# A change to a kernel

A Trainium2 kernel in raw Bass. Each change is traced through the code before it is run; then its result is given, and at the end why.

## The inputs

From the reference program:

~~~python
kernel_name = 'mk_gnn_preln_d2_gnn_r16_b816f7'
~~~

The reference program's inputs, by name, type and shape:

~~~text
x: float32 [6250, 128]
src: int32 [206250]
dst: int32 [206250]
L0_gnn_W_enc: float32 [128, 128]
L0_gnn_b_enc: float32 [128]
L0_gnn_msg_W1: float32 [2, 128, 256]
L0_gnn_msg_b1: float32 [2, 128]
L0_gnn_msg_W2: float32 [2, 128, 128]
L0_gnn_msg_b2: float32 [2, 128]
L0_gnn_upd_W: float32 [2, 128, 256]
L0_gnn_upd_b: float32 [2, 128]
L0_gnn_ln_g: float32 [2, 128]
L0_gnn_ln_b: float32 [2, 128]
L0_gnn_W_out: float32 [128, 128]
L0_gnn_b_out: float32 [128]
L1_gnn_Wl: float32 [3, 128, 128]
L1_gnn_bl: float32 [3, 128]
L1_gnn_Wr: float32 [3, 128, 128]
~~~

## The kernel

This version passes the check below. Parts that the changes do not touch are left out, as marked.

~~~python
from contextlib import ExitStack
import concourse.bass as bass
from concourse import mybir
F32 = mybir.dt.float32
BF16 = mybir.dt.bfloat16
F16 = mybir.dt.float16
I32 = mybir.dt.int32
U8 = mybir.dt.uint8
F32R = mybir.dt.float32r
ALU = mybir.AluOpType
ACT = mybir.ActivationFunctionType
AX = mybir.AxisListType.X
N = 6250
E = 206250
D = 128
P = 125
# ... lines 17 to 19 left out
L0 = 2
L1 = 3
# ... lines 22 to 27 left out
LP = 2
# ... lines 29 to 33 left out
BODY = 2 * NT // GROUP
# ... lines 35 to 75 left out
ENC, MSG, UPD_H, UPD_M, OUT, LIN_L, LIN_R = 0, 1, 5, 7, 9, 10, 13
NW = 16
CONSTANTS = 31
B_1, B_UPD, B_OUT, B_LIN = 0, 2, 4, 5
NB = 8
# ... lines 81 to 83 left out
PB = 5
TB = 10
NB_LOOPS = NT // TB
assert NB_LOOPS * TB == NT and TB % 2 == 0 and TB % PB == 0
# ... lines 88 to 93 stand in the diff
    def now(self):
        return self.base + self.k if self.i is None else self.i * self.per + (self.base + self.k)
    def did(self, ins):
        ins.then_inc(self.sem, 1)
# ... lines 98 to 101 left out
    def last(self):
# ... lines 103 to 108 left out
def build(nc, x, src, dst, W_enc, b_enc, msg_W1, msg_b1, msg_W2, msg_b2, upd_W, upd_b, ln_g, ln_b,
          W_out, b_out, Wl, bl, Wr, out):
    with ExitStack() as ctx:
        def sb(name, shape, dt=F32):
            return ctx.enter_context(nc.sbuf_tensor(name, shape, dt))
        def sem(name):
            return ctx.enter_context(nc.semaphore(name))
# ... lines 116 to 126 left out
        H = Hs[:, 1:NT + 1, :]
        AGGf = sb("AGGf", [128, (NT + 1) * W])
        AGGs = AGGf[0:P, :].rearrange("p (t d) -> p t d", d=W)
        AGG = AGGs[:, 1:NT + 1, :]
# ... lines 131 to 135 left out
        TABR = tabr[0:P, :].rearrange("p (t c d) -> p t c d", t=NT, c=2)
# ... lines 137 to 139 left out
        TABL = tabf[0:P, 0:NT * LP * D // 2].bitcast(F16).rearrange("p (t c d) -> p t c d", t=NT, c=LP)
# ... lines 141 to 144 left out
        HT = Hf.rearrange("p (t d) -> p t d", d=D)[:, 1:NT + 1, 0:P]
        X = tabf[0:P, NT * 2 * D:NT * 3 * D].rearrange("p (t d) -> p t d", d=D)
        XT = tabf[:, NT * 2 * D:NT * 3 * D].rearrange("p (t d) -> p t d", d=D)[:, :, 0:P]
        wT = sb("wT", [D, NW, D])
        wM = sb("wM", [D, L0, D])
        bias = sb("bias", [P, NB, D])
# ... lines 151 to 154 left out
        ident = sb("ident", [128, 128])
        before = sb("before", [P, P])
# ... lines 157 to 199 left out
        STAGE_WORDS = PB * 2 * D * 4 + 4 * 128
        arena_at = (nc.sbuf_base + 31) // 32 * 32
        arena = sb("arena", [128, arena_words])
        kept_words = KEPT * 126 // 2
        KEPT_END = (STAGE_WORDS + KEPT_BUFFERS * kept_words + 7) // 8 * 8
# ... lines 205 to 207 left out
        def carver(memory, words):
            at = [0]
            def carve(shape, dt=F32):
                n = 1
                for k in shape[1:]:
                    n *= k
                size = (n + 1) // 2 if dt in (BF16, F16) else n
                a = memory[0:shape[0], at[0]:at[0] + size]
                at[0] += size
                assert at[0] <= words, (at[0], words)
                if dt != F32:
                    a = a.bitcast(dt)[:, 0:n]
                dims = " ".join(f"d{k}" for k in range(1, len(shape)))
                return a.rearrange(f"p ({dims}) -> p {dims}", **{f"d{k}": shape[k] for k in range(1, len(shape))})
            return carve
        carve = carver(tabf[:, 0:(NW + L0) * D], (NW + L0) * D)
# ... lines 224 to 226 left out
        bound, linear_bound = bounds[:, 0:L0], bounds[:, L0]
        raised = carve([128, L0, D])
        lifted = carve([128, L0, D])
        power = carve([128, L0, D])
# ... lines 231 to 240 stand in the diff
        srci = carve([P, ET], I32)
        dsti = carve([P, ET], I32)
        sidx = carve([P, 2], I32)
        didx = carve([P, 2], I32)
# ... lines 245 to 248 left out
        earlier = carve([P, 2, P])
# ... lines 250 to 252 left out
        part = carve([P, 2, 2, D])
        msum = carve([P, 2, W])
        msg = carve([P, 2, W])
        carve = carver(arena, arena_words)
# ... lines 257 to 261 left out
        carve = carver(arena[:, STAGE_WORDS:], arena_words - STAGE_WORDS)
# ... lines 263 to 266 left out
        carve = carver(tabf[:, NT * 2 * D:2 * half], 2 * half - NT * 2 * D)
# ... lines 268 to 270 left out
        carve = carver(arena, arena_words)
# ... lines 272 to 274 left out
        kept = [arena[:, STAGE_WORDS + n * kept_words:STAGE_WORDS + (n + 1) * kept_words].bitcast(F16) for n in range(KEPT_BUFFERS)]
        carve = carver(Hf, NT * D)
# ... lines 277 to 279 left out
        carve = carver(AGGf, NT * W)
# ... lines 281 to 285 left out
        carve = carver(tabf[:, (NW + L0) * D:half], half - (NW + L0) * D)
        from_slots = carve([128, RG, NT, KS], BF16)
        ovint = carve([128, RG, PAIRED], I32)
        carve = carver(Hf, NT * D)
        dstl = carve([P, ET], I32)
        samp = carve([P, NT])
        carve = carver(AGGf, NT * W)
        less = carve([P, NT, RG * (NT + 2)], BF16)
        carve = carver(arena, arena_words)
# ... lines 295 to 335 left out
        psum = ctx.enter_context(nc.psum_tensor("psum", [128, 8, 512], F32))
        bank = [psum[:, k, :] for k in range(8)]
# ... lines 338 to 341 left out
        psT = [bank[0], bank[1]]
        psO = bank[2:2 + PB]
        psD = [bank[4], bank[5]]
        psM = [bank[6], bank[7]]
        psAT, psZ, psNT, psAB = bank[0:2], bank[2:4], bank[4:6], bank[6:8]
# ... lines 347 to 361 left out
        s_lin = sem("linear_weights_scaled")
        m_aT = sem("aggregate_turned")
        m_aTc = sem("aggregate_turned_copied")
# ... lines 365 to 367 left out
        m_zs = sem("update_summed")
# ... lines 369 to 372 left out
        m_h = sem("hidden_turned_copied")
# ... lines 374 to 376 left out
        m_self = sem("self_message_ready")
        m_hi = sem("halves_high_ready")
        m_low = sem("halves_low_ready")
        p_in = sem("root_bias_added")
        p_turn = sem("linear_input_turned")
        p_copy = sem("linear_input_copied")
        p_prod = sem("linear_products_ready")
        p_rows = sem("linear_table_rows_copied")
        p_root = sem("linear_root_part_ready")
# ... lines 386 to 390 left out
        s_tab = sem("linear_table_ready")
        s_agg = sem("aggregate_ready")
# ... lines 393 to 397 left out
        g_rows = [[sem(f"general_rows_gathered{k}_{u}") for u in range(2)] for k in range(L0 + L1 - 1)]
# ... lines 399 to 405 left out
        g_add = [[sem(f"general_sums_added{k}_{u}") for u in range(2)] for k in range((L0 + L1 + 1) // 2)]
# ... lines 407 to 451 left out
        l_list = sem("linear_slots_loaded")
# ... lines 453 to 484 left out
        def edge_sp(sp, k, miss):
            with sp.If(miss < 1):
                cells_sp(sp, k) if k < L0 else linear_sp(sp, k - L0)
            with sp.If(miss > 0):
                general_sp(sp, k)
                if k == L0 + L1 - 1:
                    sp.wait_ge(s_agg, L0 + L1)
# ... lines 492 to 523 left out
        def sort_sp(sp, load_weights):
# ... lines 525 to 533 left out
            for part in range(2):
                sp.wait_ge(o_read, part + 1)
# ... lines 536 to 547 left out
        def sort_pool(pool, prepare_weights, scale_weights):
            step = Steps(pool, o_pool)
            def starts(m, v):
# ... lines 551 to 562 left out
                pool.tensor_tensor(f[2], f[0], f[1], ALU.subtract).then_inc(o_kj, 1)
# ... lines 564 to 680 left out
        def sort_act(act, prepare_weights):
            def totals(n, u, starting=False):
# ... lines 683 to 685 left out
                act.copy(rtot[:, u], psTot[:, 0:RG * NT].rearrange("p (g c) -> p g c", g=RG)).then_inc(o_totc, 1)
            def copy_ranks(n, u, starting=False):
                for h in range(2):
# ... lines 689 to 691 left out
                    act.copy(ranks_bf[:, u, 2 * h:2 * h + 2], psRank[:, 2 * h:2 * h + 2]).then_inc(o_rkc, 1)
            def store(m, v, at, tiles, stored):
# ... lines 694 to 699 left out
                act.copy(XT[:, tiles, :], psTurn[:, 256:512].rearrange("k (w p) -> k w p", w=2)[:, :, 0:P]).then_inc(o_ST, 1)
# ... lines 701 to 704 left out
            def keep_slots(n, u, tile, turned):
# ... lines 706 to 711 left out
                act.copy(Sb[:, u, :, 0:KS, :], view[:, :, 0:2 * KW].rearrange("p g (a k) -> p a k g", a=2)[:, :, 0:KS, :]).then_inc(o_S, 1)
# ... lines 713 to 746 left out
            act.activation(bounds.rearrange("p l d -> p (l d)"), bank[0][:, 0:(L0 + 1) * D], ACT.Sqrt, bias=eps[:], scale=512.0).then_inc(s_root, 1)
# ... lines 748 to 752 left out
            act.activation(unscale[:], bank[1][:, 0:L0], ACT.Copy, scale=2.0 ** -TOP).then_inc(s_undo, 1)
# ... lines 754 to 758 left out
        def sort_dve(dve, input_step):
# ... lines 760 to 847 left out
            def pick_and_find(m, n, v, w, tiles, starting):
                def product(u):
                    return step.did(dve.tensor_tensor(pairs(prod), pairs(one_cell[:, u]),
                                                      pairs(ranks_bf[:, u].rearrange("p g (k c) -> p (g k) c", c=NT)), ALU.mult))
# ... lines 852 to 994 left out
        def before_it(i, k, pos, buffers, extra=0):
            at = pos % BODY
            last = at - buffers if at >= buffers else max(q for q in range(BODY) if q % buffers == at) - BODY
# ... lines 998 to 1028 left out
        def cells_sp(sp, l):
            def lists(kk, w, half, at, free):
# ... lines 1031 to 1033 left out
                for a, rows in ((0, 128), (1, CP * GW)):
                    sp.dma_start(slist[w][half][a][0:rows, 0:(k1 - k0) * RG * CELL], slots_dram[a][at, k0:k1, :]
                                 .rearrange("o k e -> o (k e)").to_broadcast([rows, (k1 - k0) * RG * CELL])).then_inc(f_list[w][half], 16)
# ... lines 1037 to 1042 left out
            for w in range(2):
                if w and l == 0:
                    sp.wait_ge(s_h, 1 + NB_LOOPS)
                for half in range(2):
                    lists(2 * l, w, half, slice(1 + w, 2 + w), LEAD + l * (4 * NT + 1))
            for c in range(NB_LOOPS):
                sp.wait_ge(m_low, l * DUOS + (c + 1) * PER)
# ... lines 1050 to 1059 left out
            for h in range(2):
# ... lines 1061 to 1066 left out
                def pair(i):
# ... lines 1068 to 1112 left out
        def cells_pe(pe, l):
            for h in range(2):
                kk = 2 * l + h
                n, ks = VISIT[h], HALVES[h]
                def gather(i, pos):
# ... lines 1118 to 1126 left out
                    part = part_of(at)
# ... lines 1128 to 1167 left out
        def cells_act(act, l):
            def own_rows(half, u, loaded, free):
# ... lines 1170 to 1172 left out
                act.copy(cur[0:CP * GW, half], stack_in[u]).then_inc(f_cur[half], 1)
            act.wait_ge(m_self, (l + 1) * DUOS)
# ... lines 1175 to 1191 left out
        def cells_dve(dve, l):
            for h in range(2):
# ... lines 1194 to 1203 left out
                def by_slot(i, w, tile, half):
# ... lines 1205 to 1209 left out
                    dve.tensor_tensor(toE[half][:, 0:count], col1[:, 0:GW].rearrange("p (o u e) -> p o u e", o=1, u=1).to_broadcast(grid),
                                      to_slots[:, :, at, k0:k0 + count].rearrange("p g o k -> p (o k) g").rearrange("p k (g e) -> p k g e", e=1)
                                      .to_broadcast(grid), ALU.is_equal).then_inc(f_toE, 1)
# ... lines 1213 to 1216 left out
                if h == 0:
                    dve.wait_ge(m_self, (l + 1) * DUOS)
# ... lines 1219 to 1236 left out
            dve.sem_inc(s_agg, 1)
# ... lines 1238 to 1267 left out
        def widen(eng, copy, i, l, q):
# ... lines 1269 to 1273 left out
            copy(cells_r[:, q % UNIT_RING], held.rearrange("p (c e) -> p c e", c=UNIT)).then_inc(l_cast[e], 1)
# ... lines 1275 to 1305 left out
        def linear_pe(pe, l):
# ... lines 1307 to 1346 left out
            if l:
                pe.wait_ge(s_tab, (l + 1) * NB_LOOPS)
# ... lines 1349 to 1372 left out
        def counts_dve(dve, l):
# ... lines 1374 to 1405 left out
            if l:
# ... lines 1407 to 1417 left out
                dve.sem_inc(s_agg, 1)
# ... lines 1419 to 1433 left out
            dve.sem_inc(s_agg, 1)
        def general_sp(sp, k):
            if k < L0:
                sp.wait_ge(m_low, (k + 1) * DUOS)
            else:
                sp.wait_ge(s_tab, (k - L0 + 1) * NB_LOOPS)
# ... lines 1440 to 1452 left out
            else:
                sp.wait_ge(h_rows, 32 * NB_LOOPS * (k + 1 - L0))
                sp.dma_start(nodes_dram.rearrange("(t p) d -> p t d", p=P), H).then_inc(g_zero, 16)
# ... lines 1456 to 1488 left out
        def general_pe(pe, k):
            done = 2 * PAIRS * k + 2
            with pe.Fori(0, PAIRS) as i:
                for u in range(2):
                    pe.wait_ge(g_drep, i * 2 + (u - 1 + done))
                    pe.wait_ge(g_same, i * 2 + done)
                    pe.transpose(psD[u][0:P, 0:P], drep[:, u, :], ident[0:P, 0:P]).then_inc(g_dT, 1)
# ... lines 1496 to 1500 left out
        def norm_act(act):
            act.wait_ge(s_var, 1)
            act.activation(std[:], var[:], ACT.Sqrt, bias=eps[0:P]).then_inc(s_std, 1)
        def general_act(act, k):
            done = 2 * PAIRS * k + 2
            with act.Fori(0, PAIRS) as i:
                for u in range(2):
                    act.wait_ge(g_sum, i * 2 + (u + 1 + done))
                    act.wait_ge(g_add[k // 2][u], i * 16 + added(k))
                    act.copy(msum[:, u, :], psM[u][0:P, 0:W]).then_inc(g_cp, 1)
        def input_variance_dve(dve, step):
            even, odd = stats[:, :, 0:3], stats[:, :, 3:6]
            step.last()
            a = step.did(dve.tensor_tensor(mean[:], even[:, :, 1], odd[:, :, 1], ALU.add))
            b = step.did(dve.tensor_tensor(sq[:], even[:, :, 1], odd[:, :, 1], ALU.subtract))
# ... lines 1516 to 1523 left out
        def duo(q):
            return slice(2 * q, 2 * q + 2)
        def block_of(c):
            return slice(c * TB, (c + 1) * TB)
        def reused(eng, s, value):
            if value > 0:
                eng.wait_ge(s, value)
        def update_pe(pe, l, q):
            pe.wait_ge(m_aTc, l * DUOS + q + 1)
            reused(pe, m_zs, l * DUOS + q - 1)
            for w in range(2):
                to = psZ[q % 2][0:P, w * D:(w + 1) * D]
                pe.matmul(to, HT[:, 2 * q + w, :], wT[:, UPD_H + l, :], start=True, stop=False)
                m = pe.matmul(to, aT[:, q % 2, w, 0:P], wM[:, l, :], start=False, stop=True)
            m.then_inc(m_z, 1)
        def turn_pe(pe, l, q):
            pe.wait_ge(m_n, (l + 1) * DUOS + q + 1)
            reused(pe, m_h, l * DUOS + q - 1)
            for w in range(2):
                m = pe.transpose(psNT[q % 2][:, w * D:w * D + P], AGG[:, 2 * q + w, 0:D], ident[0:P, 0:P])
            m.then_inc(m_nT, 1)
        def halves_pe(pe, l, q):
            if l:
                pe.wait_ge(m_h, (l - 1) * DUOS + q + 1)
            else:
                pe.wait_ge(s_h, q // PER + 2)
            reused(pe, m_raw, l * DUOS + q - 1)
            for w in range(2):
                m = pe.matmul(psAB[q % 2][0:P, w * 2 * D:(w + 1) * 2 * D], HT[:, 2 * q + w, :],
                              wT[:, MSG + 2 * l:MSG + 2 * l + 2, :].rearrange("k w d -> k (w d)"), start=True, stop=True)
            m.then_inc(m_ab, 1)
        def out_pe(pe, q):
            pe.wait_ge(m_h, (L0 - 1) * DUOS + q + 1)
            pe.wait_ge(m_raw, L0 * DUOS + q - 1)
            for w in range(2):
                m = pe.matmul(psAB[q % 2][0:P, w * D:(w + 1) * D], HT[:, 2 * q + w, :], wT[:, OUT, :], start=True, stop=True)
            m.then_inc(m_ab, 1)
        def first_pe(pe):
            pe.wait_ge(o_ST, SORTS)
            pe.wait_ge(s_scaled, 2 * L0)
            pe.wait_ge(s_wM, L0)
# ... lines 1565 to 1572 stand in the diff
                    reused(pe, m_aTc, l * DUOS + q - 1)
                    for w in range(2):
                        m = pe.transpose(psAT[q % 2][:, w * D:w * D + P], AGG[:, 2 * q + w, 0:D], ident[0:P, 0:P])
                    m.then_inc(m_aT, 1)
                if 0 <= p < DUOS:
                    update_pe(pe, l, p)
                if 0 <= p - TURN < DUOS:
                    turn_pe(pe, l, p - TURN)
                if 0 <= p - MULT < DUOS:
                    if l + 1 < L0:
# ... lines 1583 to 1588 stand in the diff
        def self_act(act, l, q):
            act.wait_ge(m_sum, l * DUOS + q + 1)
            for w in range(2):
                t = 2 * q + w
                a = act.activation(AGG[:, t, 0:D], selfm[:, q % 3, w, :], ACT.Relu, scale=selfs[0:P, t + 1:t + 2])
            a.then_inc(m_self, 1)
        def split_act(act, l, p):
            if 0 <= p - SPLIT < DUOS:
                high_act(act, l, p - SPLIT)
                self_act(act, l, p - SPLIT)
        def first_act(act):
            act.wait_ge(o_move, 48 * RG)
            act.wait_ge(s_h, 1 + NB_LOOPS)
            for p in range(MULT, DUOS + SPLIT):
                split_act(act, 0, p)
        def std_act(act, c, n):
            act.wait_ge(s_var, n + 2)
            at = block_of(c)
            act.activation(std[:, at], var[:, at], ACT.Sqrt, bias=eps[0:P], scale=1.0 / D).then_inc(s_std, 1)
# ... lines 1608 to 1614 stand in the diff
                    reused(act, m_z, l * DUOS + q - 1)
                    act.copy(aT[:, q % 2, :, 0:P], psAT[q % 2][:, 0:2 * D].rearrange("k (w p) -> k w p", w=2)[:, :, 0:P]).then_inc(m_aTc, 1)
                if 0 <= p < DUOS and p % PER == PER - 1:
                    std_act(act, p // PER, norm_at(l, 0, p // PER))
                x = p - MULT
                if last and 0 <= x < DUOS and x % PER == PER - 1:
                    std_act(act, x // PER, norm_at(l, 1, x // PER))
                if 0 <= p - PER < DUOS:
                    q = p - PER
                    act.wait_ge(m_rs, norm_at(l, 0, q // PER) + 1)
                    for w in range(2):
                        t = 2 * q + w
                        a = act.activation(AGG[:, t, 0:D], AGG[:, t, 0:D], ACT.Identity, bias=shift[:, t:t + 1], scale=rstd[:, t:t + 1])
                    a.then_inc(m_n, 1)
                if 0 <= p - TURN < DUOS:
                    q = p - TURN
                    act.wait_ge(m_nT, l * DUOS + q + 1)
                    act.activation(HT[:, duo(q), :], psNT[q % 2][:, 0:2 * D].rearrange("k (w p) -> k w p", w=2)[:, :, 0:P], ACT.Identity,
                                   bias=cols[:, C_B + l:C_B + l + 1], scale=cols[:, C_G + l:C_G + l + 1]).then_inc(m_h, 1)
                if not last:
                    split_act(act, l + 1, p)
                    continue
                if 0 <= p - TABLE < DUOS:
                    q = p - TABLE
                    act.wait_ge(m_rs, norm_at(l, 1, q // PER) + 1)
                    for w in range(2):
# ... lines 1641 to 1646 stand in the diff
            order = sorted([(c * PER + PER - 1, 0, c) for c in range(NB_LOOPS)] + [(c * PER + PER - 1 + MULT, 1, c) for c in range(NB_LOOPS)])
            return l * NB_LOOPS + [o[1:] for o in order].index((second, c))
        def statistics_dve(dve, step, c, value):
            at = block_of(c)
            even, odd = stats[:, at, 0:3], stats[:, at, 3:6]
            dve.wait_ge(m_bn, value)
            a = step.did(dve.tensor_tensor(sq[:, at], even[:, :, 1], odd[:, :, 1], ALU.subtract))
# ... lines 1654 to 1665 left out
        def split_dve(dve, l, p):
            if 0 <= p - MULT < DUOS:
                q = p - MULT
                done = l * DUOS + q
                dve.wait_ge(m_ab, done + 1)
                reused(dve, m_hi, done - 2)
                reused(dve, m_low, done - 2)
                dve.tensor_tensor(raws[:, q % 3].rearrange("p t n d -> p t (n d)"), psAB[q % 2][0:P, :].rearrange("p (t e) -> p t e", t=2),
                                  abias[:, l:l + 1].rearrange("p o n d -> p o (n d)").to_broadcast([P, 2, 2 * D]), ALU.add).then_inc(m_raw, 1)
                dve.wait_ge(m_raw, done + 1)
                reused(dve, m_self, done - 2)
                dve.tensor_tensor(selfm[:, q % 3], raws[:, q % 3, :, 0, :], raws[:, q % 3, :, 1, :], ALU.add).then_inc(m_sum, 1)
        def first_dve(dve):
            dve.wait_ge(s_pset, CONSTANTS + L0 + 2)
            dve.tensor_copy(AGG[:, :, D], selfs[0:P, 1:NT + 1])
            dve.wait_ge(s_root, 1)
            dve.tensor_reduce(reach[:, 0:1], linear_bound, AX, ALU.max)
            for p in range(MULT, DUOS + MULT):
                split_dve(dve, 0, p)
        def between_dve(dve, step, l):
            last = l + 1 == L0
            if l == 0:
                dve.wait_ge(s_agg, 1)
                dve.tensor_copy(degc[:], AGG[:, :, D]).then_inc(m_deg, 1)
                dve.wait_ge(m_deg, 1)
                dve.tensor_copy(AGG[:, :, D], selfs[0:P, 1:NT + 1])
# ... lines 1692 to 1695 left out
                step.last()
                step.did(dve.tensor_tensor(reach[:, 2:3], reach[:, 0:1], reach[:, 1:2], ALU.add))
                step.last()
                step.did(dve.tensor_tensor(reach[:, 3:4], reach[:, 2:3], reach[:, 1:2], ALU.subtract))
                step.last()
                step.did(dve.tensor_scalar(reach[:, 4:5], reach[:, 3:4].bitcast(I32), -1.0, float((254 + TOP) << 23), ALU.mult, ALU.add))
                step.did(dve.tensor_scalar(reach[:, 5:6], reach[:, 3:4], 2.0 ** -TOP, None, ALU.mult))
                step.last()
                step.did(dve.tensor_copy(reachi[:], reach[:, 4:5]))
# ... lines 1705 to 1711 stand in the diff
                    dve.wait_ge(m_spread, 2 * (l * DUOS + p + 1))
                    dve.tensor_tensor(AGG[:, duo(p), 0:D], psZ[p % 2][0:P, 0:2 * D].rearrange("p (t d) -> p t d", t=2), spread[:, p % 3], ALU.add
                                      ).then_inc(m_zs, 1)
                if last and 0 <= x < DUOS:
                    dve.wait_ge(m_ab, L0 * DUOS + x + 1)
                    dve.wait_ge(m_low, L0 * DUOS + x + 1)
                    dve.tensor_tensor(X[:, duo(x), :], X[:, duo(x), :], psAB[x % 2][0:P, 0:2 * D].rearrange("p (t d) -> p t d", t=2), ALU.add
                                      ).then_inc(m_raw, 1)
                if p < DUOS:
                    dve.wait_ge(m_zs, l * DUOS + p + 1)
                    for w in range(2):
                        o = dve.bn_stats(stats[:, 2 * p + w, :], AGG[:, 2 * p + w, 0:D])
                    o.then_inc(m_bn, 1)
                if last and 0 <= x < DUOS:
                    dve.wait_ge(m_raw, L0 * DUOS + x + 1)
                    for w in range(2):
                        o = dve.bn_stats(stats[:, 2 * x + w, :], X[:, 2 * x + w, :])
                    o.then_inc(m_bn, 1)
                if p < DUOS and p % PER == PER - 1:
                    statistics_dve(dve, step, p // PER, l * DUOS + p + 1 + (max(0, x) if last else 0))
                if last and 0 <= x < DUOS and x % PER == PER - 1:
                    statistics_dve(dve, step, x // PER, l * DUOS + min(p + 1, DUOS) + x + 1)
                if not last:
                    split_dve(dve, l + 1, p)
                if p < DUOS and p % PER == PER - 1:
                    scale_dve(dve, step, p // PER, norm_at(l, 0, p // PER))
                if not last:
# ... lines 1739 to 1744 stand in the diff
                               ).then_inc(m_low, 1)
        def first_pool(pool):
            hold(pool, "pool", o_ST, SORTS)
            for c in range(NB_LOOPS):
                pool.tensor_copy(HT[:, block_of(c), :], XT[:, block_of(c), :]).then_inc(s_h, 1)
            for q in range(DUOS):
                low_pool(pool, 0, q)
        def between_pool(pool, l):
            last = l + 1 == L0
            def bias_rows(q):
                if l * DUOS + q - 2 > 0:
                    hold(pool, "pool", m_zs, l * DUOS + q - 2)
# ... lines 1757 to 1760 left out
                pool.tensor_tensor(spread[:, q % 3], spread[:, q % 3], bias[:, B_UPD + l:B_UPD + l + 1, :].to_broadcast([P, 2, D]), ALU.add
                                   ).then_inc(m_spread, 1)
            hold(pool, "pool", s_agg, l + 1)
# ... lines 1764 to 1766 left out
            for p in range(DUOS + LOW):
                q = p - PER
                if last and q == 0:
                    hold(pool, "pool", s_x, 64)
                if last and 0 <= q < DUOS:
                    pool.tensor_tensor(X[:, duo(q), :], X[:, duo(q), :], bias[:, B_OUT:B_OUT + 1, :].to_broadcast([P, 2, D]), ALU.add).then_inc(m_low, 1)
                if p + 3 < DUOS:
                    bias_rows(p + 3)
                if not last and 0 <= p - LOW < DUOS:
                    low_pool(pool, l + 1, p - LOW)
            if last:
                hold(pool, "pool", m_low, (L0 + 1) * DUOS)
        def store_rows(act, c):
            at = slice(c * TB, (c + 1) * TB)
            for a, b in ((0, WIDE), (WIDE, P)):
# ... lines 1782 to 1852 stand in the diff
                    pool.tensor_tensor(X[:, block_of(c), :], X[:, block_of(c), :], bias[:, B_LIN + 2:B_LIN + 3, :].to_broadcast([P, TB, D]), ALU.add
                                       ).then_inc(p_in, 1)
        def general_dve(dve, step, k):
            tables = 2 if k < L0 else 1
            done = 2 * PAIRS * k + 2
            with dve.Fori(0, PAIRS) as i:
# ... lines 1859 to 1874 left out
                for u in range(2):
                    dve.wait_ge(g_dve, now[u])
                    step.did(dve.tensor_scalar(wsel[:, u, 0:1], nearl[:, u:u + 1], 0.0, None, ALU.is_gt))
                    now[u] = step.did(dve.tensor_tensor(wsel[:, u, 1:2], junk[:], dcol[:, u:u + 1], ALU.subtract))
# ... lines 1879 to 1883 left out
                for u in range(2):
                    dve.wait_ge(rows_got(k)[u], i * (16 * tables) + (16 * tables + (16 * PAIRS if k == L0 + 1 else 0)))
                    if k >= L0:
                        dve.tensor_copy(msg[:, u, 0:D], part[:, u, 0, :]).then_inc(g_msg, 1)
# ... lines 1888 to 1890 left out
                if k < L0:
# ... lines 1892 to 1894 left out
                    for u in range(2):
                        dve.wait_ge(g_dve, now[u])
                        dve.tensor_scalar(msg[:, u, 0:D], part[:, u, 0, :], 0.0, None, ALU.max).then_inc(g_msg, 1)
                step.leave(PAIRS)
            dve.wait_ge(g_back, 32 * (k + 1))
            if k < L0:
                dve.tensor_tensor(AGG[:], AGG, AGG1, ALU.add).then_inc(s_agg, 1)
# ... lines 1902 to 1906 left out
            dve.tensor_tensor(AGG[:, :, 0:D], AGG[:, :, 0:D], GSUM[0], ALU.add).then_inc(s_agg, 1)
        block = ctx.enter_context(nc.Block())
        @block.sync
        def _(sp):
# ... lines 1911 to 1937 left out
            sp.wait_ge(s_agg, L0)
# ... lines 1939 to 1941 left out
            sp.dma_start(regroup[:, :, :, 0:NT, :].rearrange("p a j t k -> p (a j) (t k)"), regroup_dram.rearrange("p a j e -> p (a j) e")
                         ).then_inc(l_list, 16)
            for k in range(L0, L0 + L1):
                edge_sp(sp, k, miss)
            sp.wait_ge(s_agg, L0 + L1)
            store_result(sp, slice(NT - TB, NT))
            sp.wait_ge(s_out, 32 * NB_LOOPS)
        @block.gpsimd
        def _(pool):
            pool.memset(ones[:], 1.0).then_inc(s_pset, 1)
            pool.memset(ident[:], 0.0).then_inc(s_pset, 1)
# ... lines 1953 to 1982 left out
            pool.tensor_copy(ident_bf[:], ident[:]).then_inc(s_pset, 1)
# ... lines 1984 to 2005 left out
            def prepare_weights():
# ... lines 2007 to 2010 left out
                for l in range(L0):
                    pool.tensor_tensor(wT[:, UPD_H + l, :], wT[:, UPD_H + l, :], ident[:], ALU.add).then_inc(s_pset, 1)
                pool.tensor_copy(abias[:, 1, 1, :], bias[:, B_1 + 1, :])
                hold(pool, "pool", s_wTc, NW + 2 * L0 + 4)
                pool.tensor_tensor(abias[:, 0, 1, :], abias[:, 0, 1, :], bias[:, B_1, :], ALU.add).then_inc(s_pset, 1)
                pool.tensor_tensor(bias[:, B_UPD, :], bias[:, B_UPD, :], cupd[:], ALU.add).then_inc(s_pset, 1)
                hold(pool, "pool", s_pset, CONSTANTS + L0 + 2)
            def scale_weights():
# ... lines 2019 to 2021 left out
                pool.tensor_tensor(squares[:, 2 * L0], wT[:, LIN_L, :], wT[:, LIN_L, :], ALU.mult).then_inc(s_square, 1)
# ... lines 2023 to 2033 left out
                pool.tensor_tensor(power, lifted, raised, ALU.subtract).then_inc(s_power, 1)
# ... lines 2035 to 2040 left out
                for l in range(L0):
                    w = wT[:, MSG + 2 * l:MSG + 2 * l + 2, :]
                    pool.tensor_tensor(w, w, factor[:, l:l + 1, :].to_broadcast([128, 2, D]), ALU.mult).then_inc(s_scaled, 1)
                    pool.tensor_tensor(abias[:, l], abias[:, l], factor[0:P, l:l + 1, :].to_broadcast([P, 2, D]), ALU.mult).then_inc(s_scaled, 1)
# ... lines 2045 to 2050 left out
            for l in range(L1):
# ... lines 2052 to 2054 left out
        def _(pe):
            def prepare_weights():
                pe.wait_ge(s_w, 16 * LOADS)
                for w in range(NW):
                    if w >= 2:
                        pe.wait_ge(s_wTc, w - 1)
                    pe.transpose(psT[w % 2][:, 0:D], wnat[:, w, :], ident[:]).then_inc(s_wT, 1)
                pe.wait_ge(s_wTc, NW)
                pe.wait_ge(s_b2, L0 + 1)
                for l in range(L0):
                    pe.matmul(psO[l][:, 0:D], wnat[:, NW + l, :], wT[:, UPD_M + l, :], start=True, stop=True)
                    pe.matmul(psO[l][0:P, D:2 * D], b2rep[:, l, :], wT[:, UPD_M + l, :], start=True, stop=True
                              ).then_inc(s_wT, 1)
                pe.wait_ge(s_pset, CONSTANTS + L0)
                halves = wT[:, MSG:MSG + 2, :].rearrange("k w d -> k (w d)")
                for to, rows, width in ((0, wnat[:, ENC, :], D), (1, b2rep[:, L0, :], P)):
                    pe.matmul(psO[2][0:width, to * 2 * D:(to + 1) * 2 * D], rows, halves, start=True, stop=True)
                    m = pe.matmul(psO[3][0:width, to * D:(to + 1) * D], rows, wT[:, UPD_H, :], start=True, stop=True)
                m.then_inc(s_wT, 1)
                pe.wait_ge(s_wTc, NW + 2 * L0 + 4)
            sort_pe(pe, prepare_weights)
            miss = load_flag(pe)
            first_pe(pe)
            for l in range(L0):
# ... lines 2079 to 2085 stand in the diff
            def prepare_weights():
                for w in range(NW):
                    act.wait_ge(s_wT, w + 1)
                    act.copy(wT[:, w, :], psT[w % 2][:, 0:D]).then_inc(s_wTc, 1)
                for l in range(L0):
                    act.wait_ge(s_wT, NW + l + 1)
                    act.copy(wM[:, l, :], psO[l][:, 0:D]).then_inc(s_wTc, 1)
                    act.copy(b2upd[:, l, :], psO[l][0:P, D:2 * D]).then_inc(s_wTc, 1)
                act.wait_ge(s_wT, NW + L0 + 1)
                act.copy(wT[:, MSG:MSG + 2, :].rearrange("k w d -> k (w d)"), psO[2][:, 0:2 * D]).then_inc(s_wTc, 1)
                act.copy(abias[:, 0].rearrange("p n d -> p (n d)"), psO[2][0:P, 2 * D:4 * D]).then_inc(s_wTc, 1)
                act.copy(wT[:, UPD_H, :], psO[3][:, 0:D]).then_inc(s_wTc, 1)
                act.copy(cupd[:], psO[3][0:P, D:2 * D]).then_inc(s_wTc, 1)
            sort_act(act, prepare_weights)
            miss = load_flag(act)
            first_act(act)
            for l in range(L0):
# ... lines 2103 to 2109 stand in the diff
            step = Steps(dve, s_dve)
            gstep = Steps(dve, g_dve)
            dve.wait_ge(s_const, 1)
            for b in range(CP):
                step.did(dve.tensor_scalar(row32[b * GW:(b + 1) * GW], row1[b * GW:(b + 1) * GW], float(b * GW), None, ALU.subtract))
            for g in range(RG):
                rows = slice(g * GW, (g + 1) * GW)
                step.did(dve.tensor_scalar(colg[rows, :], col1[rows, 0:126], float(g * GW), None, ALU.subtract))
            step.last()
# ... lines 2119 to 2124 left out
            dve.memset(invdegs[:, 0:1], 0.0)
            dve.memset(invdegs0[:, 0:1], 0.0)
            first_dve(dve)
            for l in range(L0):
# ... lines 2129 to 2135 stand in the diff
        "L0_gnn_msg_b2", "L0_gnn_upd_W", "L0_gnn_upd_b", "L0_gnn_ln_g", "L0_gnn_ln_b", "L0_gnn_W_out",
        "L0_gnn_b_out", "L1_gnn_Wl", "L1_gnn_bl", "L1_gnn_Wr"]
def kernel(**inputs):
    import numpy as np
# ... lines 2140 to 2150 left out
~~~

## The check

Each version is built for the chip and then run in the instruction-level simulator with its race detector on. The run must end, and the outputs must be finite and agree with the reference within bounds. A version can fail by a data race, a semaphore race, a deadlock, NaN or inf, wrong values, a read of memory that it has not written, or a refusal by the build. The simulator fills memory that was never written with NaN and refuses most reads of bytes that still belong to an earlier tile.

## Change 1, to the kernel above

~~~diff
--- before.py
+++ after.py
@@ -88,6 +88,8 @@
 DUOS = NT // 2
 PER = TB // 2
 TURN, MULT, SPLIT, LOW, TABLE = PER + 1, PER + 2, PER + 3, PER + 4, 2 * PER + 3
+INPUT = TABLE + 1
+INPUT_STEPS = DUOS + INPUT + 4
 class Steps:
     def __init__(self, eng, sem):
         self.eng, self.sem, self.base, self.k, self.i, self.per = eng, sem, 0, 0, None, 0
@@ -231,10 +233,9 @@
         inverse = raised
         scalei = lifted.bitcast(I32)
         carve = carver(arena, STAGE_WORDS)
-        hT = carve([128, 2, 2, 128])
-        carve = carver(arena, STAGE_WORDS)
         aT = carve([128, 2, 2, 128])
         spread = carve([P, 3, 2, D])
+        hT = arena[:, 10 * 128:14 * 128].rearrange("p (q w e) -> p q w e", q=2, w=2)
         raws = carve([P, 3, 2, 2, D])
         selfm = carve([P, 3, 2, D])
         carve = carver(arena, arena_words)
@@ -1565,8 +1566,11 @@
             for q in range(DUOS):
                 halves_pe(pe, 0, q)
         def between_pe(pe, l):
+            last = l + 1 == L0
             pe.wait_ge(s_agg, l + 1)
-            for p in range(-1, DUOS + MULT):
+            if last:
+                pe.wait_ge(s_lin, 1)
+            for p in range(-1, INPUT_STEPS if last else DUOS + MULT):
                 if p + 1 < DUOS:
                     pe.wait_ge(s_agg, l + 1)
                     q = p + 1
@@ -1583,6 +1587,8 @@
                         halves_pe(pe, l + 1, p - MULT)
                     else:
                         out_pe(pe, p - MULT)
+                if last and p >= INPUT:
+                    input_pe_step(pe, 0, p - INPUT)
         def high_act(act, l, q):
             act.wait_ge(m_raw, l * DUOS + q + 1)
             act.copy(TABH[:, :, duo(q), 0, :], raws[:, q % 3].rearrange("p t n d -> p n t d")).then_inc(m_hi, 1)
@@ -1608,7 +1614,7 @@
         def between_act(act, l):
             last = l + 1 == L0
             act.wait_ge(m_spread, 2 * l * DUOS + 1)
-            for p in range(-1, DUOS + (TABLE if last else SPLIT)):
+            for p in range(-1, INPUT_STEPS if last else DUOS + SPLIT):
                 if p + 1 < DUOS:
                     q = p + 1
                     act.wait_ge(m_aT, l * DUOS + q + 1)
@@ -1641,6 +1647,10 @@
                         t = 2 * q + w
                         a = act.activation(AGG[:, t, 0:D], X[:, t, :], ACT.Relu, bias=shift[:, t:t + 1], scale=rstd[:, t:t + 1])
                     a.then_inc(m_self, 1)
+                if p == INPUT:
+                    act.wait_ge(l_list, 16)
+                if p >= INPUT:
+                    input_act_step(act, 0, p - INPUT)
         def norm_at(l, second, c):
             if l + 1 < L0:
                 return l * NB_LOOPS + c
@@ -1705,7 +1715,7 @@
                 step.did(dve.tensor_scalar(invdegs0[:, 1:NT + 1], invdeg, reach[0:P, 5:6], None, ALU.mult))
                 step.last()
                 dve.tensor_scalar(wT[:, LIN_L, :], wT[:, LIN_L, :], reachi[:].bitcast(F32), None, ALU.mult).then_inc(s_lin, 1)
-            for p in range(DUOS + MULT):
+            for p in range(INPUT_STEPS if last else DUOS + MULT):
                 x = p - MULT
                 if p < DUOS:
                     dve.wait_ge(m_z, l * DUOS + p + 1)
@@ -1739,6 +1749,8 @@
                     continue
                 if 0 <= x < DUOS and x % PER == PER - 1:
                     scale_dve(dve, step, x // PER, norm_at(l, 1, x // PER))
+                if p >= INPUT:
+                    input_dve_step(dve, 0, p - INPUT)
         def low_pool(pool, l, q):
             hold(pool, "pool", m_hi, l * DUOS + q + 1)
             pool.tensor_tensor(TABH[:, :, duo(q), 1, :], raws[:, q % 3].rearrange("p t n d -> p n t d"), TABH[:, :, duo(q), 0, :], ALU.subtract
@@ -1782,71 +1794,73 @@
                 act.dma_start(rows_dram.rearrange("(p t) d -> p t d", p=P)[a:b, at, :].rearrange("p t d -> p (t d)"), H[a:b, at, :].rearrange("p t d -> p (t d)")).then_inc(h_rows, 16)
         def linear_at(l, q):
             return l * DUOS + q + 1
+        def turned_rows(l, q):
+            return psT[q % 2][:, 0:2 * D] if l else psT[q % 2][:, 2 * D:4 * D]
+        def input_pe_step(pe, l, p):
+            weights = wT[:, LIN_L + l:LIN_R + l + 1:LIN_R - LIN_L, :]
+            if p < DUOS:
+                if l == 0:
+                    pe.wait_ge(m_self, L0 * DUOS + p + 1)
+                reused(pe, p_copy, linear_at(l, p - 2))
+                for w in range(2):
+                    m = pe.transpose(turned_rows(l, p)[:, w * D:w * D + P], AGG[:, 2 * p + w, 0:D], ident[0:P, 0:P])
+                m.then_inc(p_turn, 1)
+            if 1 <= p <= DUOS:
+                q = p - 1
+                pe.wait_ge(p_copy, linear_at(l, q))
+                reused(pe, p_root, linear_at(l, q - (4 if l else 3)))
+                for w in range(2):
+                    m = pe.matmul(product(l, q, w), hT[:, q % 2, w, 0:P], weights, start=True, stop=True)
+                m.then_inc(p_prod, 1)
         def input_pe(pe, l):
+            pe.wait_ge(s_agg, L0 + l)
+            for p in range(DUOS + 1):
+                input_pe_step(pe, l, p)
+        def products(l, q):
             if l:
-                pe.wait_ge(s_agg, L0 + l)
-            else:
-                pe.wait_ge(s_lin, 1)
-                pe.wait_ge(m_aTc, L0 * DUOS)
-                pe.wait_ge(m_zs, L0 * DUOS)
-                pe.wait_ge(m_h, L0 * DUOS)
-            weights = wT[:, LIN_L + l:LIN_R + l + 1:LIN_R - LIN_L, :]
-            for p in range(DUOS + 1):
-                if p < DUOS:
-                    if l == 0:
-                        pe.wait_ge(m_self, L0 * DUOS + p + 1)
-                    reused(pe, p_copy, linear_at(l, p - 2))
-                    for w in range(2):
-                        m = pe.transpose(psT[p % 2][:, w * D:w * D + P], AGG[:, 2 * p + w, 0:D], ident[0:P, 0:P])
-                    m.then_inc(p_turn, 1)
-                if p >= 1:
-                    q = p - 1
-                    pe.wait_ge(p_copy, linear_at(l, q))
-                    reused(pe, p_root, linear_at(l, q - 4))
-                    for w in range(2):
-                        m = pe.matmul(psO[q % 4][0:P, w * 2 * D:(w + 1) * 2 * D].rearrange("p (n d) -> p n d", n=2), hT[:, q % 2, w, 0:P], weights,
-                                      start=True, stop=True)
-                    m.then_inc(p_prod, 1)
-        def product(q, part):
-            return psO[q % 4][0:P, :].rearrange("p (t n d) -> p t n d", t=2, n=2)[:, :, part, :]
+                return psO[q % 4][0:P, :].rearrange("p (t n d) -> p t n d", t=2, n=2)
+            return psum[0:P, 2 * (q % 3) + 2:2 * (q % 3) + 4, 2 * D:4 * D].rearrange("p t (n d) -> p t n d", n=2)
+        def product(l, q, w):
+            return products(l, q)[:, w]
+        def input_act_step(act, l, p):
+            if p < DUOS:
+                act.wait_ge(p_turn, linear_at(l, p))
+                reused(act, p_prod, linear_at(l, p - 2))
+                act.activation(hT[:, p % 2, :, 0:P], turned_rows(l, p).rearrange("k (w p) -> k w p", w=2)[:, :, 0:P], ACT.Relu).then_inc(p_copy, 1)
+            q = p - 2
+            if 0 <= q < DUOS:
+                act.wait_ge(p_rows, linear_at(l, q))
+                act.copy((TABR if l else TABL)[:, duo(q), 0, :], H[:, duo(q), :]).then_inc(m_hi, 1)
+            q = p - 4
+            if 0 <= q < DUOS and q % PER == PER - 1:
+                act.wait_ge(p_rows, linear_at(l, q))
+                store_rows(act, q // PER)
         def input_act(act, l):
-            if l == 0:
-                act.wait_ge(l_list, 16)
             for p in range(DUOS + 4):
-                if p < DUOS:
-                    act.wait_ge(p_turn, linear_at(l, p))
-                    reused(act, p_prod, linear_at(l, p - 2))
-                    act.activation(hT[:, p % 2, :, 0:P], psT[p % 2][:, 0:2 * D].rearrange("k (w p) -> k w p", w=2)[:, :, 0:P], ACT.Relu
-                                   ).then_inc(p_copy, 1)
-                q = p - 2
-                if 0 <= q < DUOS:
-                    act.wait_ge(p_rows, linear_at(l, q))
-                    act.copy((TABR if l else TABL)[:, duo(q), 0, :], H[:, duo(q), :]).then_inc(m_hi, 1)
-                q = p - 4
-                if 0 <= q < DUOS:
-                    if q % PER == PER - 1:
-                        act.wait_ge(p_rows, linear_at(l, q))
-                        store_rows(act, q // PER)
+                input_act_step(act, l, p)
+        def input_dve_step(dve, l, p):
+            if p < DUOS:
+                dve.wait_ge(p_prod, linear_at(l, p))
+                dve.tensor_copy(H[:, duo(p), :], products(l, p)[:, :, 0, :]).then_inc(p_rows, 1)
+                root = products(l, p)[:, :, 1, :]
+                if l == L1 - 1:
+                    if p == 0:
+                        dve.wait_ge(p_in, NB_LOOPS)
+                    dve.tensor_tensor(AGG[:, duo(p), 0:D], root, X[:, duo(p), :], ALU.add).then_inc(p_root, 1)
+                else:
+                    dve.tensor_tensor(AGG[:, duo(p), 0:D], root, bias[:, B_LIN + l:B_LIN + l + 1, :].to_broadcast([P, 2, D]), ALU.add
+                                      ).then_inc(p_root, 1)
+            q = p - 2
+            if 0 <= q < DUOS:
+                dve.wait_ge(m_hi, L0 * DUOS + linear_at(l, q))
+                table = TABR if l else TABL
+                high = TABR[:, duo(q), 0, :].bitcast(F32) if l else TABL[:, duo(q), 0, :]
+                low = dve.tensor_tensor(table[:, duo(q), 1, :], H[:, duo(q), :], high, ALU.subtract)
+                if q % PER == PER - 1:
+                    low.then_inc(s_tab, 1)
         def input_dve(dve, l):
             for p in range(DUOS + 2):
-                if p < DUOS:
-                    dve.wait_ge(p_prod, linear_at(l, p))
-                    dve.tensor_copy(H[:, duo(p), :], product(p, 0)).then_inc(p_rows, 1)
-                    if l == L1 - 1:
-                        if p == 0:
-                            dve.wait_ge(p_in, NB_LOOPS)
-                        dve.tensor_tensor(AGG[:, duo(p), 0:D], product(p, 1), X[:, duo(p), :], ALU.add).then_inc(p_root, 1)
-                    else:
-                        dve.tensor_tensor(AGG[:, duo(p), 0:D], product(p, 1), bias[:, B_LIN + l:B_LIN + l + 1, :].to_broadcast([P, 2, D]), ALU.add
-                                          ).then_inc(p_root, 1)
-                q = p - 2
-                if 0 <= q < DUOS:
-                    dve.wait_ge(m_hi, L0 * DUOS + linear_at(l, q))
-                    table = TABR if l else TABL
-                    high = TABR[:, duo(q), 0, :].bitcast(F32) if l else TABL[:, duo(q), 0, :]
-                    low = dve.tensor_tensor(table[:, duo(q), 1, :], H[:, duo(q), :], high, ALU.subtract)
-                    if q % PER == PER - 1:
-                        low.then_inc(s_tab, 1)
+                input_dve_step(dve, l, p)
         def input_pool(pool, l):
             if l == 1:
                 for c in range(NB_LOOPS):
@@ -2079,7 +2093,8 @@
                 edge_pe(pe, l, miss)
                 between_pe(pe, l)
             for l in range(L1):
-                input_pe(pe, l)
+                if l:
+                    input_pe(pe, l)
                 edge_pe(pe, L0 + l, miss)
         @block.scalar
         def _(act):
@@ -2103,7 +2118,8 @@
                 edge_act(act, l, miss)
                 between_act(act, l)
             for l in range(L1):
-                input_act(act, l)
+                if l:
+                    input_act(act, l)
                 edge_act(act, L0 + l, miss)
         @block.vector
         def _(dve):
@@ -2129,7 +2145,8 @@
                 edge_dve(dve, gstep, l, miss)
                 between_dve(dve, step, l)
             for l in range(L1):
-                input_dve(dve, l)
+                if l:
+                    input_dve(dve, l)
                 dve.wait_ge(s_tab, (l + 1) * NB_LOOPS)
                 edge_dve(dve, gstep, L0 + l, miss)
 _INS = ["x", "src", "dst", "L0_gnn_W_enc", "L0_gnn_b_enc", "L0_gnn_msg_W1", "L0_gnn_msg_b1", "L0_gnn_msg_W2",
~~~

### Trace

1. The hunks, in order.
 - Constants: `INPUT = TABLE + 1`, `INPUT_STEPS = DUOS + INPUT + 4`. From `TB = 10` and N/P = 50 tiles: DUOS 25, PER 5, TURN 6, MULT 7, TABLE 13, INPUT 14, INPUT_STEPS 43.
 - `hT` moves to `arena[:, 1280:1792]`.
 - `between_pe`, `between_act`, `between_dve`: last-layer loops run to 43 and call the input steps; PE waits `s_lin`, ACT waits `l_list`.
 - `input_*_step`: for l = 0, turned rows go to columns 256:512 of banks 0/1, products to columns 256:512 of banks 2..7. The waits on `m_aTc`, `m_zs`, `m_h` at L0*DUOS go.
 - Main loops: `if l:` guards the old input calls.

2. Does the new `hT` hit live data? `aT` takes 2*2*128 = 512 words, [0:512). `spread` takes 768, [512:1280). `raws` starts at 1280 with 1536 words, so `hT` is exactly `raws[:, 0]`. In the last layer `split_dve` sits behind `if not last`, so nothing writes `raws`. Its last readers (`high_act`, `low_pool`, the `selfm` sum) belong to layer 1's table, and both edge paths wait `m_low` before gathering, ahead of `s_agg` 2. `hT` no longer covers `aT`, as the overlap in time requires. Whether `regroup` lies there is in left-out lines.

3. Are the operands legal? `psum[0:P, 2:4, 256:512]` viewed as p t n d and indexed by w gives [125, 2, 128]: 256 fp32 in one bank per matmul. The weights view is [128, 2, D]. DVE reads both banks through a later free step, with one PSUM input. The root add takes its second input from SBUF. Legal.

4. Do the buffer counts hold? Products for l = 0 use pairs 2-3, 4-5, 6-7 by q % 3. `reused(pe, p_root, linear_at(l, q - 3))` waits for q-2 increments, so duo q-3 is consumed. Turned rows wait `p_copy` at p-1, so duo p-2 is consumed. `hT[q % 2]` is rewritten after `p_prod` reaches p-1, so duo p-2's matmuls are done. For l = 1 the ring returns to four banks, after PE's wait on `s_agg` L0+1. Counts close.

5. Does the merged order deadlock? At DVE p = 14, input step 0 waits `p_prod` 1, issued by PE in its step 15. PE step 15 needs, among others:
 - `m_zs` for duo 13, DVE step 13;
 - `m_n` for duo 9, ACT step 14;
 - `m_h` for duo 8, ACT step 14;
 - `m_self` for duo 1, the table part of ACT step 14;
 - `p_copy` 1, the end of ACT step 14.
ACT step 14 also runs `std_act` for block 2, which needs DVE's step-14 statistics. Those stand before the DVE input step, as does `scale_dve`. No cycle. At p = 20, ACT step 20 copies rows of q = 4, needing `p_rows` 5, DVE step 18. At the tail, p = 42 gives input step 28: ACT stores block 4 (q = 24), and the other branches are guarded by `< DUOS`.

6. Can `l_list` or `s_lin` block? `s_lin` is incremented in DVE's prelude before its p loop, and no printed line makes that wait on PE's last-layer work. The `l_list` DMA follows `sp.wait_ge(s_agg, L0)`; three lines between are left out. Nothing printed makes it depend on ACT past step 14.

7. Are SBUF reuses ordered? DVE writes H duo s, the columns of HT duo s. The last reader, `out_pe(s)`, precedes `m_ab`, `m_raw`, bn_stats, scale, `m_self`, the transpose and `p_prod`. AGG duo s is overwritten by the root part only after its transpose led to `p_turn`, `p_copy` and `p_prod`. TABL covers the old message table, whose gathers ended before `s_agg` 2. These close.

8. Do product starts break the accumulation in `psZ`? `update_pe` issues `start=True, stop=False` and then `start=False, stop=True` adjacent for each w, with no other matmul between them. The Trainium skill states that matmuls complete in program order and that a start clears bits, not data, over the bank. No partial sum is lost.

9. Are the banks themselves kept apart? Formerly banks 0..5 passed to the input stage only after `m_aTc`, `m_zs` and `m_h` reached L0*DUOS. Now turn and update results sit in columns 0:256 while input results sit in columns 256:512 of the same banks, concurrently. Take PE step 14: `turned_rows(0, 0)` is written to bank 0, columns 256:512, and `p_turn` becomes 1. ACT then reads it with `act.activation(hT[:, 0, ...], turned_rows(0, 0) ...)`, incrementing `p_copy`.

10. What holds PE's next write to bank 0? PE step 15 begins with q = 16 and writes `psAT[16 % 2]`, bank 0, columns 0:256, all partitions. Its waits are `s_agg` and `reused(pe, m_aTc, l * DUOS + q - 1)` = 25 + 15, met when duo 14 was copied, in ACT step 13. Neither involves `p_copy` 1. PE's earlier wait on `p_copy` in step 14 asks for `linear_at(0, -2)` = -1 and is skipped, and no product is issued in that step. So the AT transpose into bank 0 and ACT's read of bank 0 are both enabled by finished work, with no edge between them.

11. Is this one trip only? At PE step 20, AT duo 21 goes to bank 1, needing `m_aTc` 25 + 20. ACT's step-19 read of turned duo 5 is in bank 1, and PE's step-19 `p_copy` waits reach only duo 4. The pattern recurs while p + 1 < 25.

12. Does a second pair of engines meet too? DVE's `products(0, 0)` spans banks 2 and 3. After issuing product 0 in step 15, PE step 16 runs `update_pe(16)` into `psZ[0]`, bank 2, waiting `m_zs` 25 + 15 (duo 14, before DVE's input step 0) and `m_aTc`. Nothing waits for DVE's reads of product 0. Likewise duo 7's products in banks 4 and 5 meet `turn_pe`, and duo 2's in banks 6 and 7 meet `out_pe`.

13. Do disjoint columns save it? The Trainium skill's PSUM page says that two engines on one bank and 32-partition quadrant at once collide even at disjoint columns, and that the guard must be by bank, not by address. Both accesses cover all four quadrants, so the quadrant exception does not apply.

14. Weighing. SBUF reuse, ring counts and progress close. The remaining fault is PE writing the low half of a bank while ACT (banks 0/1) or DVE (banks 2..7) reads the high half, unordered. It is first possible at PE step 15. A checker that compared only byte ranges would let it through, which leaves some room for a pass. The forecast is a PSUM bank conflict, reported as a data race.

Verdict before the run: it fails with a data race (chance of passing: 42 in 100).

### Result

The version failed with a data race.

~~~text
PsumBankConflict: PSUM bank conflict (core 0): Activation READ(psum) and the earlier PE WRITE(psum) both use PSUM bank 0, partitions 0-31, and nothing orders them: the earlier instruction is PE instruction #72326 and engine Activation is only synchronized with PE instructions through #72324.
Prior Instruction I-7692 :  PE Matmult out=[dt.float32@psum_set+128:[[4096, 128], [1, 125]]] in=[dt.float32@ident_set:[[128, 125], [1, 125]], dt.float32@AGGf_set+4386:[[6579, 125], [1, 128]]] start_tensor_calc=True stop_tensor_calc=True is_transpose=True tile_size=(128, 128) tile_position=(0, 0)  update:S[aggregate_turned]++1
Current Instruction I-10843 : ACT Activation wait:S[linear_input_turned]>=1 out=[dt.float32@arena_set+1280:[[11808, 128], [128, 2], [1, 125]]] in=[dt.float32@psum_set+256:[[4096, 128], [128, 2], [1, 125]], 0, 1, 0] func=ActivationFunctionType.Relu  update:S[linear_input_copied]++1
~~~

## Trying a fix

Steps 9 to 11 found this fault: PE #72326, the `psAT` transpose into bank 0, columns 0:256, and ACT's `linear_input_turned` read at column 256 are unordered, because `aggregate_turned_copied` says nothing of `p_copy`. Step 12's banks 2 to 7 need both orders, and products also need a later DVE step.

~~~diff
--- before.py
+++ after.py
@@ -1572,8 +1572,12 @@
                 pe.wait_ge(s_lin, 1)
             for p in range(-1, INPUT_STEPS if last else DUOS + MULT):
+                if last and p < DUOS + MULT:
+                    reused(pe, p_root, linear_at(0, p - INPUT - 2))
                 if p + 1 < DUOS:
                     pe.wait_ge(s_agg, l + 1)
                     q = p + 1
                     reused(pe, m_aTc, l * DUOS + q - 1)
+                    if last:
+                        reused(pe, p_copy, linear_at(0, q - INPUT - 2))
                     for w in range(2):
                         m = pe.transpose(psAT[q % 2][:, w * D:w * D + P], AGG[:, 2 * q + w, 0:D], ident[0:P, 0:P])
@@ -1590,4 +1594,6 @@
                 if last and p >= INPUT:
                     input_pe_step(pe, 0, p - INPUT)
+            if last:
+                pe.wait_ge(p_root, DUOS)
         def high_act(act, l, q):
             act.wait_ge(m_raw, l * DUOS + q + 1)
@@ -1750,6 +1756,6 @@
                 if 0 <= x < DUOS and x % PER == PER - 1:
                     scale_dve(dve, step, x // PER, norm_at(l, 1, x // PER))
-                if p >= INPUT:
-                    input_dve_step(dve, 0, p - INPUT)
+                if p > INPUT:
+                    input_dve_step(dve, 0, p - INPUT - 1)
         def low_pool(pool, l, q):
             hold(pool, "pool", m_hi, l * DUOS + q + 1)
@@ -1810,4 +1816,8 @@
                 pe.wait_ge(p_copy, linear_at(l, q))
                 reused(pe, p_root, linear_at(l, q - (4 if l else 3)))
+                if l == 0:
+                    pe.wait_ge(m_zs, (L0 - 1) * DUOS + min(p + INPUT + 1, DUOS))
+                    pe.wait_ge(m_h, (L0 - 1) * DUOS + min(p + INPUT - TURN + 1, DUOS))
+                    pe.wait_ge(m_raw, L0 * DUOS + min(p + INPUT - MULT + 1, DUOS))
                 for w in range(2):
                     m = pe.matmul(product(l, q, w), hT[:, q % 2, w, 0:P], weights, start=True, stop=True)
~~~

Every PE write now follows the finished reads of its bank: `p_copy` guards banks 0 and 1, `p_root` the update, turn and output writes, and `m_zs`, `m_h`, `m_raw` the products. Starting DVE's input one step later breaks the cycle those last waits would form; its last step, 26, falls at p = 41, below 43. The final wait guards the handover. Deadlock by a miscount, or an arena overlap in left-out lines that the first fault hid, remains the risk. Chance of passing: 80 in 100.

The patched version passed the check.

The pass confirms the patched version as a whole; it was not run on a chip, and no hunk was run alone. The patch cures the fault but adds more order than needed: each l = 0 product waits for `m_zs`, `m_h` and `m_raw`, though its bank pair serves only one of those stages. DVE's input stage starts one step later, still inside the last layer's loop. No run shows that the closing `p_root` wait is needed.

## Why change 1 failed

The rule is bank × quadrant, not address: the Trainium skill's page, "PSUM — Partial Sum Buffer", says that disjoint columns still collide, with error 1004 and mostly wrong data for the reader. A chip would be harmed when the two overlap in time, and nothing printed in the failing version forbids that.

Before the change, `input_pe` ran after the whole `between_pe` loop, so PE's order and ACT's wait on `p_turn` put every aggregate transpose ahead of that read.

The trace in hindsight. Steps 9 and 10 decided it: they derived the pair and showed that no edge joins it.

Step 12 named a second fault, `psZ[0]`, `turn_pe` and `out_pe` against DVE's product reads. The code bears it out, but it was not run to a report. Steps 12 and 14 missed the opposite direction: in PE step 18 product 3 goes to banks 2 and 3 with no wait for DVE's read of `psZ[1]`, bank 3, for duo 17. They also missed ACT's reads of `psNT` beside DVE's reads of duo 7's products in banks 4 and 5. The patched version orders those banks in both directions: `p_root` before the older stages write, and `m_zs`, `m_h` and `m_raw` before a product is written.

Step 14's doubt, a checker by byte ranges, is settled: disjoint columns of one bank conflicted. Steps 2, 6 and 7 rest partly on left-out lines; the patched version's pass raised no fault from them in the simulator.

To carry over. When two formerly separated stages are overlapped by splitting each PSUM bank by columns, check every access against each other engine's unfinished accesses to the same bank and quadrant, whatever the columns and in both directions, reads against reads included, and count whether the waits order them.
